# A change to a kernel

A Trainium2 kernel in raw Bass. Each change is traced through the code before it is run; then its result is given, and at the end why.

## The inputs

From the reference program:

~~~python
kernel_name = 'mk_gnn_resnorm_d2_gnn_r8_4ca959'
~~~

The reference program's inputs, by name, type and shape:

~~~text
x: float32 [1250, 512]
src: int32 [40000]
dst: int32 [40000]
edge_attr_64: float32 [40000, 64]
L0_gnn_ln1_g: float32 [512]
L0_gnn_ln1_b: float32 [512]
L0_gnn_Wl: float32 [512, 512]
L0_gnn_Wr: float32 [512, 512]
L0_gnn_att: float32 [8, 64]
L0_gnn_gat_bias: float32 [512]
L0_gnn_ln2_g: float32 [512]
L0_gnn_ln2_b: float32 [512]
L0_gnn_W1: float32 [512, 2048]
L0_gnn_b1: float32 [2048]
L0_gnn_W2: float32 [2048, 512]
L0_gnn_b2: float32 [512]
L1_gnn_W_e: float32 [64, 512]
L1_gnn_b_e: float32 [512]
L1_gnn_W1: float32 [512, 1024]
L1_gnn_b1: float32 [1024]
L1_gnn_g1: float32 [1024]
L1_gnn_beta1: float32 [1024]
L1_gnn_W2: float32 [1024, 512]
L1_gnn_b2: float32 [512]
L1_gnn_g2: float32 [512]
L1_gnn_beta2: float32 [512]
L1_gnn_eps: float32 []
~~~

## The kernel

This version passes the check below. Parts that the changes do not touch are left out, as marked.

~~~python
from contextlib import ExitStack
import numpy as np
import concourse.bass as bass
from concourse import mybir
P = 128
N, D, E = 1250, 512, 40000
H = 8
C = D // H
FC = D // P
ED = 64
F1 = 2048
F2 = 1024
NT = (N + P - 1) // P
NP = NT * P
LAST = N - (NT - 1) * P
TPG = 4
GE = TPG * P
NC = (E + GE - 1) // GE + 1
NG = NC - 1 + NT - 1
NG += -NG % 4
T = NG * TPG
UN = 2 * TPG
Q = NG // 2
GA = 4
QA = NG // GA
RW = D + H
EP = NC * GE
# ... lines 28 to 30 left out
KEY = 4096
CH = P // H
# ... lines 33 to 39 stand in the diff
F32 = mybir.dt.float32
FR = mybir.dt.float32r
BF = mybir.dt.bfloat16
I32 = mybir.dt.int32
AX = mybir.AxisListType.X
def need(eng, sem, n):
    if not isinstance(n, int) or n > 0:
        eng.wait_ge(sem, n)
def gnn_kernel(nc, x, src, dst, ea, ln1_g, ln1_b, Wl, Wr, att, gat_bias, ln2_g, ln2_b, W1, b1, W2, b2,
               W_e, b_e, V1, c1, g1, beta1, V2, c2, g2, beta2, eps, out):
    with ExitStack() as ctx:
        def sem(name):
            return ctx.enter_context(nc.semaphore(name))
        def dram(name, shape, dt=F32):
            return nc.dram_tensor(name, shape, dt).ap()
        src_pad, dst_pad = dram("src_pad", [EP], I32), dram("dst_pad", [EP], I32)
        ea_pad = dram("ea_pad", [EP, ED])
        e_scr = dram("e_scr", [2 * H, T * P])
        xl_tab, x2_tab = dram("xl_tab", [NP, RW]), dram("x2_tab", [NP, D])
        def put(region, name, shape, dt=F32):
            size = int(np.prod(shape[1:])) * (2 if dt == BF else 4)
            t = nc.alloc_sbuf_tensor_at(name, shape, dt, offset=region[0])
            region[0] += (size + 31) // 32 * 32
            return t
        base = [17408]
        ident = put(base, "ident", [P, P])
        iota = put(base, "iota", [P, P])
        iota_b, ident_b = put(base, "iota_b", [P, P], BF), put(base, "ident_b", [P, P], BF)
        ident_r = put(base, "ident_r", [P, P], FR)
        iota_i = put(base, "iota_i", [P, P], I32)
        ones = put(base, "ones", [P, P])
        x_sb = put(base, "x_sb", [P, NT, D])
# ... lines 72 to 77 stand in the diff
        src_idx = put(base, "src_idx", [P, T], I32)
        key = put(base, "key", [P, T])
# ... lines 80 to 85 stand in the diff
               ("beta1", beta1, F2 // P), ("c2", c2, FC), ("g2", g2, FC), ("beta2", beta2, FC))
        NPAR = sum(k for _, _, k in PAR)
# ... lines 88 to 91 left out
        par_at, at = {}, 0
# ... lines 93 to 109 left out
        cols = put(base, "cols", [P, 16])
        hT = put(base, "hT", [P, FC, NP])
        lo = base[0]
        ring = [lo]
        gat = put(ring, "gat", [P, UN, RW])
        zbuf = put(ring, "zbuf", [P, UN, RW])
# ... lines 116 to 118 left out
        onehot = put(ring, "onehot", [P, 2, TPG, P], FR)
# ... lines 120 to 122 left out
        hi = ring[0]
        ra = [hi]
# ... lines 125 to 127 left out
        rz = [ra_end]
# ... lines 129 to 133 left out
        rs = [lo]
        dst_i = put(rs, "dst_i", [P, E // 125], I32)
        dst_f = put(rs, "dst_f", [P, E // 125])
        rl = [rs[0]]
# ... lines 138 to 148 left out
        rs[0] = max(rs[0], rk[0])
        ngf, sf = put(rs, "ngf", [1, NG]), put(rs, "sf", [1, NG])
        ngb = put(rs, "ngb", [P, NG])
        xl_sb = put(rs, "xl_sb", [P, 2, RW])
        prod = put(rs, "prod", [P, D])
# ... lines 154 to 163 stand in the diff
        X2 = bwd
        assert rb[0] <= ra_end
        rowbuf = put(rb, "rowbuf", [1, 6, P])
        rw = [hi]
        W1_sb = put(rw, "W1_sb", [P, FC, F1])
        W2_sb = put(rw, "W2_sb", [P, F1 // P, D])
        rh = [lo]
        hid = put(rh, "hid", [P, F1 // P, D])
# ... lines 172 to 194 stand in the diff
        ps_bf = [ps[:, 6 + h, :].bitcast(BF) for h in range(2)]
        ps_row = [psf[:, 2 * s * D:2 * s * D + RW] for s in range(2)]
        names = """dst_in wqkv_in par_in par2_in bc_in pad_in ea_pad_in cst cstv cnt_ready rp_ready tab_ready ngb_ready chunk_ready
        lists_in lists_f listT lists_ready var_ready root_ready zt_ready ztT hT_ready xl_mm xr_mm xl_cp xr_cp xl_dve xr_dve
# ... lines 199 to 212 stand in the diff
        x_part = [sem(f"x_part{t}") for t in range(4)]
        x2_stored = [sem(f"x2_stored{t}") for t in range(4)]
        f1_bank = (2, 3, 6, 7)
        early_bank = (0, 1, 2, 3, 6, 7)
        pr_bank = (1, 3, 4, 5)
# ... lines 218 to 223 left out
        def _(sp):
# ... lines 225 to 227 left out
            sp.wait_ge(S["cst"], 1)
            sp.dma_start(x_sb[0:LAST, NT - 1, :], x[(NT - 1) * P:N, :]).then_inc(x_part[3], 16)
            sp.wait_ge(S["par_in"], 48)
# ... lines 231 to 236 stand in the diff
                         ea.rearrange("(a b) c -> a (b c)", a=k)).then_inc(S["ea_pad_in"], 16)
            for t in range(NT):
                sp.wait_ge(S["xl_cp"], t + 1)
                sp.wait_ge(S["xl_dve"], t + 1)
                sp.dma_start(xl_tab[t * P:(t + 1) * P, :], xl_sb[:, t % 2, :]).then_inc(xl_stored[t % 2], 16)
# ... lines 242 to 253 left out
            for j in range(F1 // P):
                sp.wait_ge(S["msg_ready"], (j + 1) * T // (F1 // P + 2))
                if j % 4 == 0:
                    sp.dma_start(W1_sb[:, j // 4, :], W1[j // 4 * P:(j // 4 + 1) * P, :]).then_inc(S["w_in"], 16)
                sp.dma_start(W2_sb[:, j, :], W2[j * P:(j + 1) * P, :]).then_inc(S["w_in"], 16)
            def store_table(t0, t1):
                for t in range(t0, t1):
                    sp.wait_ge(S["x2_ready"], t + 1)
                    sp.dma_start(x2_tab[t * P:(t + 1) * P, :], vrow[:, t % 4, :]).then_inc(x2_stored[t % 4], 16)
            store_table(0, NT - 2)
# ... lines 264 to 284 stand in the diff
                sp.dma_start(out[t * P:t * P + r, :], fin[0:r, t, :]).then_inc(out_stored[t % 2], 16)
            for half in out_stored:
                sp.wait_ge(half, NT // 2 * 16)
        @block.gpsimd
        def _(pool):
            g = nc.gpsimd
            g.memset(x_sb[:, NT - 1, :], 0.0).then_inc(S["cst"], 1)
# ... lines 292 to 295 left out
            g.memset(padz[:], 0.0).then_inc(S["cst"], 1)
# ... lines 297 to 302 stand in the diff
            pool.wait_ge(S["cst"], 12)
            for m, off in ((ident, 0), (shift_dn, H), (shift_up, -H)):
                g.affine_select(out=m[:], in_=m[:], compare_op=ALU.is_equal, fill=0.0, base=off,
                                pattern=[[-1, P]], channel_multiplier=1).then_inc(S["cst"], 1)
# ... lines 307 to 324 stand in the diff
                g.indirect_dma_start(
# ... lines 326 to 331 stand in the diff
                g.tensor_tensor(x_sb[:, t, :], x_sb[:, t, :], gb_bc[:], ALU.add).then_inc(S["xg_ready"], 1)
            g.tensor_tensor(b2_bc[:], b2_bc[:], gb_bc[:], ALU.subtract).then_inc(S["xg_ready"], 1)
            pool.wait_ge(S["lists_ready"], 2)
# ... lines 335 to 337 left out
            def gather_groups(q):
                for j in range(GA):
                    G, k0 = GA * q + j, j * TPG
# ... lines 341 to 345 left out
                    pool.sem_inc(S["gate"], 1)
                    for k in range(k0, k0 + TPG):
                        g.indirect_dma_start(
                            out=gat_a[:, k, :].bitcast(F32), out_offset=None, in_=xl_tab[:, :],
                            in_offset=bass.IndirectOffsetOnAxis(ap=idx_stage[:, k:k + 1], axis=0),
# ... lines 351 to 356 left out
            def gather_again(q):
                for j in range(GA):
                    G, k0 = GA * q + j, j * TPG
                    need(pool, S["agg_done"], TPG * (G - GA + 1))
                    pool.wait_ge(staged["c"], G + 1)
                    pool.sem_inc(S["gate"], 1)
                    for k in range(k0, k0 + TPG):
                        g.indirect_dma_start(
                            out=gat_c[:, k, :], out_offset=None, in_=xl_tab[:, :],
                            in_offset=bass.IndirectOffsetOnAxis(ap=idx_stage[:, k:k + 1], axis=0),
                        ).then_inc(gath["c"][k], 16)
            pool.wait_ge(S["es_hi"], H * 16)
            pool.wait_ge(S["es_lo"], H * 16)
            gather_again(0)
            pool.wait_ge(S["m_ready"], 1)
            g.memset(acc[:], 0.0).then_inc(S["acc_zero"], 1)
            with pool.Fori(1, QA) as q:
# ... lines 374 to 382 stand in the diff
            for j, (name, v, _) in enumerate(PAR):
# ... lines 384 to 467 left out
            for ch in range(3):
# ... lines 469 to 471 left out
                for f in range(F1 // P):
# ... lines 473 to 476 left out
                        affine_T(n + TPG, (n + TPG) % 2, S["z2T"], ln2gc, ln2bc, S["h2T_ready"])
# ... lines 478 to 518 stand in the diff
                             scale=bnsc[:, f:f + 1]).then_inc(ready, 1)
            n = 0
            early = F2 // P - 2
            for f in range(F2 // P):
                for ch in range(3):
                    w = min(D, N - ch * D)
                    act.wait_ge(S["u_mm"], n + 1)
# ... lines 526 to 553 left out
        def _(dve):
            v = nc.vector
            count = [0]
            def link(ins):
                count[0] += 1
                ins.then_inc(S["dvec"], 1)
                dve.wait_ge(S["dvec"], count[0])
# ... lines 561 to 610 left out
            def lists_by_tile():
                dve.wait_ge(S["listT"], 2)
                def by_tile(t_):
                    return t_[:].rearrange("p (g k) -> p g k", k=TPG)
                def from_lists(bank):
                    return ps[:, bank, 0:TPG * NG].rearrange("p (k g) -> p g k", k=TPG)
                ngb_t = ngb[:].unsqueeze(2).broadcast_to([P, NG, TPG])
                v.tensor_copy(by_tile(src_idx), from_lists(7)).then_inc(S["lists_ready"], 1)
# ... lines 619 to 622 left out
                link(v.tensor_scalar(key[:], key[:], 1.0, None, ALU.add))
                v.memset(cols[:], 0.0).then_inc(S["lists_ready"], 1)
                for b in range(CT):
# ... lines 626 to 631 stand in the diff
                v.tensor_copy(ident_r[:], ident[:])
                link(v.tensor_copy(ident_b[:], ident[:]))
# ... lines 634 to 670 left out
            for t in range(NT + 2):
# ... lines 672 to 676 left out
                if t >= 2:
# ... lines 678 to 682 left out
                    v.tensor_reduce(xl_sb[:, u % 2, D:RW], prod[:].rearrange("p (h c) -> p h c", h=H), AX,
                                    ALU.add).then_inc(S["xl_dve"], 1)
                    dve.wait_ge(S["xr_cp"], u + 1)
                    if u == NT - 1:
# ... lines 687 to 694 stand in the diff
                ramp, d = (iota_b, drel_b) if to is onehot_b else (iota, drel)
                v.tensor_tensor(to[:, h], ramp[:].unsqueeze(1).broadcast_to([P, TPG, P]),
                                d[:, bass.ds(TPG * G, TPG)].unsqueeze(2).broadcast_to([P, TPG, P]),
                                ALU.is_equal).then_inc(ready, 1)
# ... lines 699 to 702 left out
            def split_rows(q, first, last):
                for u in range(GA * FC):
# ... lines 705 to 709 left out
                    if c == 0:
                        k0 = u // FC * TPG
# ... lines 712 to 795 left out
            def add_sums(G, h, src_ps, width, done, agg):
                n = dve.value_load(ng_i[0:1, bass.ds(G, 1)], min_val=0, max_val=NT - 1)
                dve.wait_ge(agg, TPG * G + TPG)
                need(dve, done, G)
                v.tensor_tensor(acc[:, bass.ds(n, 1), 0:width], acc[:, bass.ds(n, 1), 0:width],
                                src_ps.unsqueeze(1), ALU.add).then_inc(done, 1)
# ... lines 802 to 850 left out
            def layer1_rows(t0, t1):
# ... lines 852 to 854 left out
                    v.tensor_tensor(x_sb[0:r, t, :], x_sb[0:r, t, :], ps[0:r, 4 + t % 2, :], ALU.add).then_inc(S["u_ready"], 1)
                dve.wait_ge(S["u_ready"], t1)
                ln_stats(lambda t: x_sb[:, t, :], t0, t1)
                for t in range(t0, t1):
                    i = ln_rows(x_sb[:, t, :], x_sb[:, t, :], t)
                link(i)
                for t in range(t0, t1):
# ... lines 862 to 912 stand in the diff
                    dve.wait_ge(cp, 3 * f + 3)
# ... lines 914 to 923 left out
                v.tensor_tensor(bnsh[:, fs], be_[:, fs], bnsh[:, fs], ALU.subtract).then_inc(S["bn_scaled"], 1)
# ... lines 925 to 947 left out
        def _(pe):
            tm = nc.tensor
# ... lines 950 to 952 left out
            def edge_counts():
# ... lines 954 to 959 left out
            def group_columns():
                pe.wait_ge(S["tab_ready"], 1)
                tm.matmul(ps[:, 6, 0:NG], ones[0:1, :], ngf[:], start=True, stop=True)
                tm.matmul(ps[0:NG, 6, NG:NG + 1], sf[:], ones[0:1, 0:1], start=True, stop=True).then_inc(S["ngb_ready"], 1)
            def group_lists():
                for j in range(2):
                    pe.wait_ge(S["lists_f"], j + 1)
# ... lines 967 to 978 stand in the diff
                    pe.wait_ge(S["zt_ready"], t + 1)
# ... lines 980 to 982 left out
                if t > 0:
# ... lines 984 to 987 left out
                    for w, bank, done in ((0, 2, S["xl_mm"]), (1, 4, S["xr_mm"])):
                        if u >= 2:
                            pe.wait_ge(S["xl_cp" if w == 0 else "xr_dve"], u - 1)
                        for c in range(FC):
# ... lines 992 to 997 stand in the diff
                    pe.wait_ge(S["hT_ready"], NT)
# ... lines 999 to 1010 left out
            def source_rows(i, q, u):
                c, k0 = u % FC, u // FC * TPG
# ... lines 1013 to 1033 left out
            def phase_a(q, first, last):
                for u in range(GA * FC):
# ... lines 1036 to 1040 left out
                    if u % FC == 0 and not (last and j == GA - 1):
                        onehot_T(GA * q + j + 1, 1 - j % 2)
            pe.wait_ge(S["lists_ready"], 2)
            pe.wait_ge(S["xr_dve"], NT)
# ... lines 1045 to 1050 stand in the diff
                phase_a(q, False, False)
            phase_a(QA - 1, False, True)
            for c in range(1, FC):
                scores(T - FC + c, NG - 1, 1, c)
            pe.wait_ge(S["e_out"], NG)
# ... lines 1056 to 1061 left out
            for way in range(2):
                shift = shift_dn if way == 0 else shift_up
                k0 = 3 + 6 * way
# ... lines 1065 to 1106 left out
            for ch in range(3):
# ... lines 1108 to 1119 left out
                for t in range(4 * ch, 4 * ch + (w + P - 1) // P):
                    r = min(P, N - t * P)
                    if t >= 2:
                        pe.wait_ge(S["u_ready"], t - 1)
                    for f in range(F1 // P):
                        if t == 4 * ch:
                            pe.wait_ge(S["hid_ready"], ch * (F1 // P) + f + 1)
# ... lines 1127 to 1185 stand in the diff
                    w = min(D, N - ch * D)
                    if n >= 4:
                        pe.wait_ge(S["u_cp"], n - 3)
                    for c in range(FC):
                        m = tm.matmul(ps[:, f1_bank[n % 4], 0:w], V1_sb[:, c, f * P:(f + 1) * P], hT[:, c, ch * D:ch * D + w],
                                      start=(c == 0), stop=(c == FC - 1))
# ... lines 1192 to 1198 stand in the diff
                    if n >= 2:
                        pe.wait_ge(S["y_cp"], n - 1)
                    for k in range(F2 // P):
                        if n == 0:
                            pe.wait_ge(S["sT_ready"], k + 1)
# ... lines 1204 to 1245 left out
~~~

## The check

Each version is built for the chip and then run in the instruction-level simulator with its race detector on. The run must end, and the outputs must be finite and agree with the reference within bounds. A version can fail by a data race, a semaphore race, a deadlock, NaN or inf, wrong values, a read of memory that it has not written, or a refusal by the build. The simulator fills memory that was never written with NaN and refuses most reads of bytes that still belong to an earlier tile.

## Change 1, to the kernel above

~~~diff
--- before.py
+++ after.py
@@ -33,7 +33,17 @@
 CT = T // CH
 CL = CT * P
 BIG = 2.0 ** 100
-MS = 224
+WD = 64
+NW = NP // WD
+CE = 2 * P
+NC2 = (E + CE - 1) // CE
+NG2 = NC2 + NW - 1
+HG = NG2 // 2
+T2 = 2 * NG2
+SB = D // 2
+RING = 16
+SUM_BANK = (0, 2, 7)
+assert NG2 % 2 == 0 and HG <= P and (NC2 + 1) * CE <= EP and RING % 2 == 0
 LN_EPS = 1e-5
 ALU = mybir.AluOpType
 ACT = mybir.ActivationFunctionType
@@ -72,6 +82,7 @@
         acc = put(base, "acc", [P, NT, RW])
         runs = nc.alloc_sbuf_tensor_at("runs", [P, CL + 16], F32, offset=base[0] - (NT * RW * 4 + 31) // 32 * 32)
         assert CL + 16 <= NT * RW
+        e_at = base[0]
         e_all = put(base, "e_all", [P, T * H])
         drel = put(base, "drel", [P, T])
         drel_b = put(base, "drel_b", [P, T], BF)
@@ -80,6 +91,10 @@
         ng_i = put(base, "ng_i", [1, NG], I32)
         s_i = put(base, "s_i", [1, NG], I32)
         chunk_i = put(base, "chunk_i", [NG, 1], I32)
+        src2 = put(base, "src2", [P, T2], I32)
+        drel2 = put(base, "drel2", [P, T2])
+        win_i = put(base, "win_i", [1, NG2], I32)
+        off_i = put(base, "off_i", [1, NG2], I32)
         idx_stage = put(base, "idx_stage", [P, GA * TPG], I32)
         PAR = (("ln1_g", ln1_g, FC), ("ln1_b", ln1_b, FC), ("att", att.rearrange("h c -> (h c)"), FC),
                ("ln2_g", ln2_g, FC), ("ln2_b", ln2_b, FC), ("b1", b1, F1 // P), ("c1", c1, F2 // P), ("g1", g1, F2 // P),
@@ -154,10 +169,24 @@
         pads_i = put(rs, "pads_i", [4, NPAD // 4], I32)
         padz_i = put(rs, "padz_i", [4, NPAD // 4], I32)
         padz = put(rs, "padz", [PADP, NPAD * ED // PADP])
+        fl_i = put(rs, "fl_i", [1, 2 * NC2 - 1], I32)
+        flw = put(rs, "flw", [1, 2, NC2 + 1])
+        gxdv = put(rs, "gxdv", [1, 2, NC2 + 1])
+        gcol_i, gcol = put(rs, "gcol_i", [P, 2], I32), put(rs, "gcol", [P, 2])
+        gcmp2 = put(rs, "gcmp2", [HG, 2, NC2 + 1])
+        chunk2 = put(rs, "chunk2", [HG, 2])
+        chunk2_i = put(rs, "chunk2_i", [HG, 2], I32)
+        win2 = put(rs, "win2", [HG, 2])
+        winf = put(rs, "winf", [1, NG2])
+        winb = put(rs, "winb", [P, NG2])
+        rx = [e_at]
+        lst2_i = put(rx, "lst2_i", [HG, 2, 2, CE], I32)
+        lst2_f = put(rx, "lst2_f", [HG, 2, 2, CE])
+        assert rx[0] <= e_at + T * H * 4
         lst_i = put(rl, "lst_i", [NG, 2, GE], I32)
         lst_f = put(rl, "lst_f", [NG, 2, GE])
         dcol = put(rl, "dcol", [P, T])
-        assert max(rl[0], rs[0]) <= hi, (rl[0], rs[0], hi)
+        assert rl[0] <= hi, (rl[0], hi)
         rb = [hi]
         X, fwd, bwd = (put(rb, n, [P, CL]) for n in ("X", "fwd", "bwd"))
         perm = fwd
@@ -172,23 +201,27 @@
         lnz = put(rh, "lnz", [P, 2, D])
         vrow = put(rh, "vrow", [P, 4, D])
         assert rh[0] <= hi
-        rv = [hi]
-        V1_sb = put(rv, "V1_sb", [P, FC, F2])
-        rd = [rv[0]]
-        uT = put(rv, "uT", [P, F2 // P, NP])
-        ea_g = put(rd, "ea_g", [P, 2, TPG * ED])
-        ea_hl = put(rd, "ea_hl", [P, 2, TPG, 2 * ED], FR)
-        eaT = put(rd, "eaT", [P, 2, GE], FR)
+        rd = [hi]
+        acc2 = put(rd, "acc2", [P, NW, SB])
+        ea_g = put(rd, "ea_g", [P, 4, 2 * ED])
+        ea_hl = put(rd, "ea_hl", [P, 2, 2, 2 * ED], FR)
+        eaT = put(rd, "eaT", [P, 2, CE], FR)
         We2 = put(rd, "We2", [P, D])
         We_hi, We_lo = put(rd, "We_hi", [P, D], FR), put(rd, "We_lo", [P, D], FR)
         assert rd[0] <= hi + FC * F1 * 4
-        m_hi, m_lo = put(rd, "m_hi", [P, 4, MS], FR), put(rd, "m_lo", [P, 4, MS], FR)
+        rv = [hi + FC * F1 * 4]
+        V1_sb = put(rv, "V1_sb", [P, FC, F2])
+        V2_sb = put(rv, "V2_sb", [P, F2 // P, D])
+        rg = [lo]
+        rows2 = put(rg, "rows2", [P, RING, D])
+        onehot2 = put(rg, "onehot2", [P, 4, 2, WD])
+        assert rg[0] <= hi
         rv2 = [lo]
-        yT = put(rv2, "yT", [P, FC, NP])
-        fin = put([hi], "fin", [P, NT, D])
-        V2_sb = put(rv2, "V2_sb", [P, F2 // P, D])
+        uT = put(rv2, "uT", [P, F2 // P, NP])
+        fin = put([lo], "fin", [P, NT, D])
+        yT = put([hi], "yT", [P, FC, NP])
         assert rv2[0] <= hi, (rv2[0], hi)
-        end = max(r[0] for r in (ra, rz, rb, rw, rv, rd))
+        end = max(r[0] for r in (ra, rz, rb, rw, rv, rd, rs))
         assert end <= 229344, (lo, hi, end)
         ps = ctx.enter_context(nc.psum_tensor("ps", [P, 8, D], F32))
         psf = ps[:].rearrange("p b n -> p (b n)")
@@ -199,14 +232,16 @@
         ot_p ot_ready o_ready xr_staged t_done hi_ready lo_ready sc_done e_out slin_ready xg_ready es_hi es_lo
         perm_ready permk_ready kT xk_p k_ready xs_ready colp_p colp rowp rowv carry_p carry_c m_ready ex_ready exT ex_back
         o2_ready msg_ready agg_done acc_done acc_zero w_in z2_ready z2T h2T_ready f1_mm hid_ready f2_mm u_ready
-        x2_ready we_in We_ready v2_in ea_hi ea_split ea_p ea_ready tw_done t_ready m2_ready m2_rest o3_ready ag2_done acc2_done v_in hhT_p hhT_ready
-        u_mm u_cp bn_scaled sT_ready y_mm y_cp yT_ready yb_p yb_last v_ready v_last fin_ready
+        x2_ready we_in We_ready v2_in ea_hi ea_split ea_p ea_ready tw_done t_ready m2_ready o3_ready ag2_done acc2_done v_in
+        ends_in ends_ready bc2_p cols2_ready row2_p row2_ready tab2_ready gcol_in scl_ready wb_p lists2_in lists2_f list2T lists2_ready
+        acc2_in hh_p hh_a hh_v u_mm u_cp bn_scaled sT_ready y_mm y_cp yT_ready yb_p yb_last v_ready v_last fin_ready
         gate dvec par_T par_ready""".split()
         S = {n: sem(n) for n in names}
-        gath = {ph: [sem(f"gath_{ph}{i}") for i in range(GA * TPG if ph == "a" else UN)] for ph in "ad"}
+        gath = {"a": [sem(f"gath_a{i}") for i in range(GA * TPG)]}
+        gath["d"] = gath["a"]
         gath["c"] = gath["a"]
-        staged = {ph: sem(f"staged_{ph}") for ph in "acd"}
-        ea_in = [sem(f"ea_in{i}") for i in range(2)]
+        staged = {ph: sem(f"staged_{ph}") for ph in "ac"}
+        ea_in = [sem(f"ea_in{i}") for i in range(4)]
         est_stored = [sem(f"est_stored{i}") for i in range(2)]
         xl_stored = [sem(f"xl_stored{i}") for i in range(2)]
         out_stored = [sem(f"out_stored{i}") for i in range(2)]
@@ -231,6 +266,10 @@
             sp.dma_start(Wlr[:, 0], Wl.rearrange("(c p) n -> p c n", p=P)).then_inc(S["wqkv_in"], 16)
             sp.dma_start(Wlr[:, 1], Wr.rearrange("(c p) n -> p c n", p=P)).then_inc(S["wqkv_in"], 16)
             sp.dma_start(dst_i[0:125, :], dst.rearrange("(p f) -> p f", p=125)).then_inc(S["dst_in"], 16)
+            sp.dma_start(fl_i[0:1, 0:NC2 - 1], dst[0:(NC2 - 1) * CE].rearrange("(c e) -> e c", e=CE)[0:1, :], allow_slow_non_contiguous=True).then_inc(S["ends_in"], 16)
+            sp.dma_start(fl_i[0:1, NC2 - 1:NC2], dst[(NC2 - 1) * CE:(NC2 - 1) * CE + 1].unsqueeze(0)).then_inc(S["ends_in"], 16)
+            sp.dma_start(fl_i[0:1, NC2:], dst[0:(NC2 - 1) * CE].rearrange("(c e) -> e c", e=CE)[CE - 1:CE, :],
+                         allow_slow_non_contiguous=True).then_inc(S["ends_in"], 16)
             sp.wait_ge(S["wqkv_in"], 32)
             k = 320
             sp.dma_start(ea_pad[0:E, :].rearrange("(a b) c -> a (b c)", a=k),
@@ -264,21 +303,36 @@
             sp.wait_ge(S["f1_mm"], 3 * F1 // P)
             for half in range(2):
                 sp.dma_start(We2[half * ED:(half + 1) * ED, :], W_e[:, :]).then_inc(S["we_in"], 16)
-            sp.dma_start(V1_sb[:], V1.rearrange("(c p) n -> p c n", p=P)).then_inc(S["v_in"], 16)
             sp.wait_ge(S["ea_pad_in"], 16)
             sp.wait_ge(S["pad_in"], 5 * 16)
-            def edge_features(q):
-                for h in range(2):
-                    need(sp, S["ea_split"], 2 * q + h - 1)
-                    s = sp.value_load(s_i[0:1, bass.ds(2 * q + h, 1)], min_val=0, max_val=EP - GE)
-                    sp.dma_start(ea_g[:, h, :].rearrange("p (k c) -> p k c", k=TPG),
-                                 ea_pad[bass.ds(s, GE), :].rearrange("(k p) c -> p k c", p=P)).then_inc(ea_in[h], 16)
-            edge_features(0)
+            def edge_features(G):
+                if G >= 4:
+                    sp.wait_ge(S["ea_split"], G - 3)
+                s = sp.value_load(off_i[0:1, G:G + 1], min_val=0, max_val=EP - CE)
+                sp.dma_start(ea_g[:, G % 4, :].rearrange("p (k c) -> p k c", k=2),
+                             ea_pad[bass.ds(s, CE), :].rearrange("(k p) c -> p k c", p=P)).then_inc(ea_in[G % 4], 16)
+            def by_window(t0, t1):
+                for b in range(2):
+                    for hh in range(2):
+                        sp.dma_start(acc2[b * WD:(b + 1) * WD, 2 * t0 + hh:2 * t1:2, :],
+                                     acc[hh * WD:(hh + 1) * WD, t0:t1, b * SB:(b + 1) * SB]).then_inc(S["acc2_in"], 16)
+            for G in range(4):
+                edge_features(G)
+            sp.wait_ge(S["scl_ready"], 1)
+            by_window(0, NT - 2)
             store_table(NT - 2, NT)
-            with sp.Fori(1, Q) as q:
-                edge_features(q)
-            sp.wait_ge(S["acc2_done"], NG)
-            sp.dma_start(V2_sb[:], V2.rearrange("(c p) n -> p c n", p=P)).then_inc(S["v2_in"], 16)
+            for t in range(NT - 2, NT):
+                sp.wait_ge(S["scl_ready"], t - NT + 4)
+                by_window(t, t + 1)
+            sp.wait_ge(S["u_ready"], NT)
+            for G in range(4, NG2):
+                edge_features(G)
+                if G % 8 == 0 and G // 8 <= FC:
+                    c = G // 8 - 1
+                    sp.dma_start(V1_sb[:, c, :], V1[c * P:(c + 1) * P, :]).then_inc(S["v_in"], 16)
+                if G % 8 == 0 and FC < G // 8 <= FC + F2 // P:
+                    c = G // 8 - 1 - FC
+                    sp.dma_start(V2_sb[:, c, :], V2[c * P:(c + 1) * P, :]).then_inc(S["v2_in"], 16)
             for t in range(NT):
                 r = P if t < NT - 1 else LAST
                 sp.wait_ge(S["fin_ready"], t + 1)
@@ -297,6 +351,7 @@
             g.iota(iota_i[:], pattern=[[1, P]], base=0, channel_multiplier=0).then_inc(S["cst"], 1)
             g.iota(bounds_i[:], pattern=[[P, 16]], base=0, channel_multiplier=0).then_inc(S["cst"], 1)
             g.iota(iotaK_i[:], pattern=[[GE, P]], base=0, channel_multiplier=0).then_inc(S["cst"], 1)
+            g.iota(gcol_i[:], pattern=[[HG, 2]], base=0, channel_multiplier=1).then_inc(S["gcol_in"], 1)
             g.memset(ident[:], 1.0).then_inc(S["cst"], 1)
             g.memset(shift_dn[:], 1.0).then_inc(S["cst"], 1)
             g.memset(shift_up[:], 1.0).then_inc(S["cst"], 1)
@@ -307,18 +362,6 @@
             for t_, a in ((att_bc, att.rearrange("h c -> (h c)")), (gb_bc, gat_bias), (b2_bc, b2), (be_bc, b_e)):
                 g.dma_start(t_[:], a.partition_broadcast(P)).then_inc(S["bc_in"], 16)
             g.dma_start(epsc[:], eps.partition_broadcast(P)).then_inc(S["bc_in"], 16)
-            def gather(q, ph, table, width, consumed, step):
-                for k0 in range(0, UN, step):
-                    need(pool, consumed, UN * q + k0 + step - UN)
-                    g.tensor_copy(idx_stage[:, k0:k0 + step],
-                                  src_idx[:, bass.ds(UN * q + k0, step)]).then_inc(staged[ph], 1)
-                    pool.wait_ge(staged[ph], UN // step * q + k0 // step + 1)
-                    pool.sem_inc(S["gate"], 1)
-                    for k in range(k0, k0 + step):
-                        g.indirect_dma_start(
-                            out=gat[:, k, 0:width], out_offset=None, in_=table[:, :],
-                            in_offset=bass.IndirectOffsetOnAxis(ap=idx_stage[:, k:k + 1], axis=0),
-                        ).then_inc(gath[ph][k], 16)
             pool.wait_ge(S["chunk_ready"], 1)
             pool.wait_ge(S["pad_in"], 5 * 16)
             for j, lst in enumerate((dst_pad, src_pad)):
@@ -326,6 +369,13 @@
                     out=lst_i[:, j, :], out_offset=None, in_=lst.rearrange("(c n) -> c n", n=GE),
                     in_offset=bass.IndirectOffsetOnAxis(ap=chunk_i[:, 0:1], axis=0),
                 ).then_inc(S["lists_in"], 16)
+            pool.wait_ge(S["cols2_ready"], 1)
+            for b in range(2):
+                for j, lst in enumerate((dst_pad, src_pad)):
+                    g.indirect_dma_start(
+                        out=lst2_i[:, b, j, :], out_offset=None, in_=lst.rearrange("(c n) -> c n", n=CE),
+                        in_offset=bass.IndirectOffsetOnAxis(ap=chunk2_i[:, b:b + 1], axis=0),
+                    ).then_inc(S["lists2_in"], 16)
             pool.wait_ge(S["zt_ready"], NT)
             pool.wait_ge(S["bc_in"], 5 * 16)
             for t in range(NT):
@@ -374,9 +424,15 @@
                 gather_again(q)
             for j in range(4):
                 pool.wait_ge(x2_stored[j], len(range(j, NT, 4)) * 16)
-            gather(0, "d", x2_tab, D, S["t_ready"], 2)
-            with pool.Fori(1, Q) as q:
-                gather(q, "d", x2_tab, D, S["t_ready"], 2)
+            pool.sem_inc(S["gate"], 1)
+            for t in range(T2):
+                if t >= RING:
+                    pool.wait_ge(S["ag2_done"], t - RING + 1)
+                    pool.sem_inc(S["gate"], 1)
+                g.indirect_dma_start(
+                    out=rows2[:, t % RING, :], out_offset=None, in_=x2_tab[:, :],
+                    in_offset=bass.IndirectOffsetOnAxis(ap=src2[:, t:t + 1], axis=0),
+                ).then_inc(gath["d"][t % RING], 16)
         @block.scalar
         def _(act):
             a = nc.scalar
@@ -478,41 +534,35 @@
                     n += 1
                     if ch == 2 and f == F1 // P // 2:
                         root(rstd[:, 0:NT - 2])
-            def edge_hi(G, h):
-                act.wait_ge(ea_in[h], 16 * (G // 2) + 16 if isinstance(G, int) else 8 * (G - h) + 16)
+            def edge_hi(G):
+                act.wait_ge(ea_in[G % 4], 16 * (G // 4) + 16)
                 need(act, S["ea_p"], G - 1)
-                a.copy(ea_hl[:, h, :, 0:ED], ea_g[:, h, :].rearrange("p (k c) -> p k c", k=TPG)).then_inc(S["ea_hi"], 1)
-            def edge_T(G, h):
+                a.copy(ea_hl[:, G % 2, :, 0:ED], ea_g[:, G % 4, :].rearrange("p (k c) -> p k c", k=2)).then_inc(S["ea_hi"], 1)
+            def edge_T(G):
                 act.wait_ge(S["ea_p"], G + 1)
-                need(act, S["tw_done"], TPG * (G - 2) + TPG)
-                a.copy(eaT[:, h, :], ps[:, 6, :]).then_inc(S["ea_ready"], 1)
-            def messages(q, first, last):
-                for u in range(UN):
-                    i, G, h = UN * q + u, 2 * q + u // TPG, u // TPG
-                    if u % TPG == 0 and not (last and h == 1):
-                        edge_T(G + 1, 1 - h)
-                    if u % TPG == 0 and not last:
-                        edge_hi(G + 2, h)
-                    act.wait_ge(S["t_ready"], i + 1)
-                    need(act, S["ag2_done"], i - 3)
-                    cols_ = slice(MS if u % TPG else 0, D)
-                    if u % TPG:
-                        a.activation(m_hi[:, u % 4, :], zbuf[:, u % 4, 0:MS], ACT.Relu)
-                    a.activation(zbuf[:, 4 + u % 4, cols_], zbuf[:, u % 4, cols_], ACT.Relu).then_inc(S["m2_ready"], 1)
+                need(act, S["tw_done"], 2 * (G - 2) + 2)
+                a.copy(eaT[:, G % 2, :], ps[:, 6, G % 2 * CE:G % 2 * CE + CE]).then_inc(S["ea_ready"], 1)
             act.wait_ge(S["we_in"], 32)
             a.copy(We_hi[:], We2[:]).then_inc(S["We_ready"], 1)
-            edge_hi(0, 0)
-            edge_hi(1, 1)
+            edge_hi(0)
+            edge_hi(1)
             for t in range(NT - 2, NT):
                 root(rstd[:, t:t + 1])
-            edge_T(0, 0)
-            messages(0, True, False)
-            with act.Fori(1, Q - 1) as q:
-                messages(q, False, False)
-            messages(Q - 1, False, True)
-            for t in range(NT):
-                act.wait_ge(S["hhT_p"], t + 1)
-                a.copy(hT[:, :, t * P:(t + 1) * P], ps[:, t % 2, :].rearrange("p (c n) -> p c n", c=FC)).then_inc(S["hhT_ready"], 1)
+            edge_T(0)
+            edge_hi(2)
+            edge_T(1)
+            for t in range(T2):
+                G = t // 2
+                act.wait_ge(S["t_ready"], t + 1)
+                a.activation(rows2[:, t % RING, :], rows2[:, t % RING, :], ACT.Relu).then_inc(S["m2_ready"], 1)
+                if t % 2 == 0 and G + 3 < NG2:
+                    edge_hi(G + 3)
+                if t % 2 == 1 and G + 2 < NG2:
+                    edge_T(G + 2)
+            for r in range(NW // 4):
+                act.wait_ge(S["hh_p"], 2 * r + 1)
+                a.copy(hT[:, 0::2, r * 4 * WD:(r + 1) * 4 * WD].rearrange("p b (w d) -> p b w d", w=4),
+                       ps[:, 0, :].rearrange("p (w b d) -> p b w d", w=4, b=2)).then_inc(S["hh_a"], 1)
             def silu(t_, f, n, ready):
                 act.wait_ge(S["bn_scaled"], n)
                 a.activation(t_[:, f, 0:N], t_[:, f, 0:N], ACT.Silu, bias=bnsh[:, f:f + 1],
@@ -626,6 +676,55 @@
                     i = v.tensor_copy(permk[:, b * P:(b + 1) * P].rearrange("p (j h) -> p j h", j=CH),
                                       key[:].rearrange("p (j b) -> p b j", b=CT)[:, b, :].unsqueeze(2).broadcast_to([P, CH, H]))
                 i.then_inc(S["permk_ready"], 1)
+            def window_rows():
+                link(v.memset(flw[:], float(NW - 1)))
+                link(v.memset(gxdv[:, 0, 0:1], 0.0))
+                dve.wait_ge(S["ends_in"], 48)
+                link(v.tensor_scalar(fl_i[:], fl_i[:], 6, None, ALU.arith_shift_right))
+                v.tensor_copy(flw[:, 0, 0:NC2], fl_i[:, 0:NC2])
+                link(v.tensor_copy(flw[:, 1, 0:NC2 - 1], fl_i[:, NC2:]))
+                pairs, none = gcmp2[0:1, 0, 0:NC2], gcmp2[0:1, 1, 0:NC2]
+                link(v.memset(none, 0.0))
+                link(v.scalar_tensor_tensor(pairs, flw[:, 1, 0:NC2], 1.0, flw[:, 0, 0:NC2], ALU.add, ALU.subtract))
+                link(v.tensor_tensor_scan(gxdv[:, 0, 1:], pairs, none, 0.0, ALU.add, ALU.add))
+                link(v.tensor_tensor(flw[:, 1], flw[:, 0], gxdv[:, 0], ALU.subtract))
+                v.tensor_copy(gxdv[:, 1, 0:1], flw[:, 1, 0:1])
+                v.tensor_tensor(gxdv[:, 1, 1:], flw[:, 1, 1:], flw[:, 1, 0:NC2], ALU.subtract).then_inc(S["ends_ready"], 1)
+            def window_columns():
+                dve.wait_ge(S["gcol_in"], 1)
+                link(v.tensor_copy(gcol[:], gcol_i[:]))
+                dve.wait_ge(S["bc2_p"], 1)
+                def over_groups(j):
+                    at = P + j * (NC2 + 1)
+                    return ps[0:HG, 6, at:at + NC2 + 1].unsqueeze(1).broadcast_to([HG, 2, NC2 + 1])
+                link(v.tensor_tensor(gcmp2[:], over_groups(0), gcol[0:HG].unsqueeze(2).broadcast_to([HG, 2, NC2 + 1]), ALU.is_le))
+                link(v.tensor_reduce(chunk2[:], gcmp2[:], AX, ALU.add))
+                link(v.tensor_scalar(chunk2[:], chunk2[:], -1.0, None, ALU.add))
+                v.tensor_copy(chunk2_i[:], chunk2[:]).then_inc(S["cols2_ready"], 1)
+                link(v.tensor_tensor(gcmp2[:], gcmp2[:], over_groups(1), ALU.mult))
+                link(v.tensor_reduce(win2[:], gcmp2[:], AX, ALU.add))
+                link(v.tensor_tensor(win2[:], win2[:], gcol[0:HG], ALU.add))
+                v.tensor_scalar(win2[:], win2[:], float(NW - 1), None, ALU.min).then_inc(S["cols2_ready"], 1)
+            def window_tables():
+                dve.wait_ge(S["row2_p"], 1)
+                v.tensor_scalar(off_i[:], ps[0:1, 7, NG2:2 * NG2], float(CE), None, ALU.mult).then_inc(S["tab2_ready"], 1)
+                v.tensor_copy(win_i[:], ps[0:1, 7, 0:NG2]).then_inc(S["tab2_ready"], 1)
+                v.tensor_copy(winf[:], ps[0:1, 7, 0:NG2]).then_inc(S["row2_ready"], 1)
+            def window_spread():
+                dve.wait_ge(S["wb_p"], 1)
+                link(v.tensor_copy(winb[:], ps[:, 6, P:P + NG2]))
+            def lists2_in():
+                dve.wait_ge(S["lists2_in"], 64)
+                v.tensor_copy(lst2_f[:], lst2_i[:]).then_inc(S["lists2_f"], 1)
+            def lists2_by_tile():
+                dve.wait_ge(S["list2T"], 1)
+                def by_tile(t_):
+                    return t_[:].rearrange("p (g k) -> p k g", k=2)
+                def from_lists(bank):
+                    return ps[:, bank, 0:T2].rearrange("p (k g) -> p k g", k=2)
+                v.tensor_copy(by_tile(src2), from_lists(7)).then_inc(S["lists2_ready"], 1)
+                link(v.scalar_tensor_tensor(by_tile(drel2), winb[:].unsqueeze(1).broadcast_to([P, 2, NG2]), -float(WD),
+                                            from_lists(6), ALU.mult, ALU.add))
             def score_vectors():
                 dve.wait_ge(S["cst"], 15)
                 v.tensor_copy(iota_b[:], iota[:])
@@ -687,8 +786,9 @@
                         dve.wait_ge(S["cst"], 3)
                     v.tensor_tensor(xr_lo[:, u, :], ps[:, 4 + u % 2, :], xr_hi[:, u, :].bitcast(F32),
                                     ALU.subtract).then_inc(S["xr_dve"], 1)
-                for at_, step in ((3, tables_of_tiles), (4, tables_of_groups), (6, group_columns), (8, lists_in),
-                                  (9, lists_by_tile)):
+                for at_, step in ((3, tables_of_tiles), (3, window_rows), (4, tables_of_groups), (5, window_columns),
+                                  (6, group_columns), (7, window_tables), (8, window_spread), (8, lists_in),
+                                  (9, lists_by_tile), (10, lists2_in), (11, lists2_by_tile)):
                     if t == at_:
                         step()
             def build_onehot(G, h, ready, to):
@@ -862,51 +962,53 @@
                     if t >= 4:
                         dve.wait_ge(x2_stored[t % 4], 16 * (t // 4))
                     v.tensor_tensor(vrow[:, t % 4, :], x_sb[:, t, :], be_bc[:], ALU.add).then_inc(S["x2_ready"], 1)
-                link(v.tensor_scalar(acc[:, t0:t1, 0:D], x_sb[:, t0:t1, :], cols[:, 15:16], None, ALU.mult))
+                v.tensor_scalar(acc[:, t0:t1, 0:D], x_sb[:, t0:t1, :], cols[:, 15:16], None, ALU.mult).then_inc(S["scl_ready"], 1)
             layer1_rows(0, NT - 2)
-            def edge_rest(G, h):
+            def edge_rest(G):
                 dve.wait_ge(S["ea_hi"], G + 1)
-                v.tensor_tensor(ea_hl[:, h, :, ED:2 * ED], ea_g[:, h, :].rearrange("p (k c) -> p k c", k=TPG),
-                                ea_hl[:, h, :, 0:ED].bitcast(F32), ALU.subtract).then_inc(S["ea_split"], 1)
-            def message_rest(i, u):
-                dve.wait_ge(S["m2_ready"], i + 1)
-                v.scalar_tensor_tensor(m_lo[:, u % 4, :], zbuf[:, u % 4, 0:MS], 0.0, m_hi[:, u % 4, :].bitcast(F32),
-                                       ALU.max, ALU.subtract).then_inc(S["m2_rest"], 1)
-            def edge_sum(q, first, last):
-                for u in range(UN):
-                    i, G, h = UN * q + u, 2 * q + u // TPG, u // TPG
-                    dve.wait_ge(gath["d"][u], 16 * q + 16)
-                    dve.wait_ge(S["tw_done"], i + 1)
-                    if u % TPG:
-                        need(dve, S["m2_rest"], (TPG - 1) * G + u % TPG - TPG + 1)
-                    else:
-                        need(dve, S["m2_ready"], i - 3)
-                    v.tensor_tensor(zbuf[:, u % 4, 0:D], gat[:, u, 0:D], ps[:, pr_bank[u % 4], :], ALU.add).then_inc(S["t_ready"], 1)
-                    if (u - 2) % TPG and not (first and u < 2):
-                        message_rest(i - 2, (u - 2) % UN)
-                    if u % TPG == 0 and not last:
-                        edge_rest(G + 2, h)
-                    if u % TPG == 3 and not (first and h == 0):
-                        add_sums(G - 1, 1 - h, ps[:, 2 * (1 - h), :], D, S["acc2_done"], S["ag2_done"])
-                    if u % TPG == 3 and not (last and h == 1):
-                        need(dve, S["ag2_done"], TPG * G)
-                        build_onehot(G + 1, 1 - h, S["o3_ready"], onehot)
+                v.tensor_tensor(ea_hl[:, G % 2, :, ED:2 * ED], ea_g[:, G % 4, :].rearrange("p (k c) -> p k c", k=2),
+                                ea_hl[:, G % 2, :, 0:ED].bitcast(F32), ALU.subtract).then_inc(S["ea_split"], 1)
+            def window_onehot(G):
+                need(dve, S["ag2_done"], 2 * (G - 4) + 2)
+                v.tensor_tensor(onehot2[:, G % 4], iota[:, 0:WD].unsqueeze(1).broadcast_to([P, 2, WD]),
+                                drel2[:, 2 * G:2 * G + 2].unsqueeze(2).broadcast_to([P, 2, WD]),
+                                ALU.is_equal).then_inc(S["o3_ready"], 1)
+            def add_window(G):
+                w = dve.value_load(win_i[0:1, G:G + 1], min_val=0, max_val=NW - 1)
+                dve.wait_ge(S["ag2_done"], 2 * G + 2)
+                if G:
+                    dve.wait_ge(S["acc2_done"], G)
+                v.tensor_tensor(acc2[:, bass.ds(w, 1), :], acc2[:, bass.ds(w, 1), :],
+                                ps[:, SUM_BANK[G % 3], 0:SB].unsqueeze(1), ALU.add).then_inc(S["acc2_done"], 1)
             dve.wait_ge(S["We_ready"], 1)
             v.tensor_tensor(We_lo[:], We2[:], We_hi[:].bitcast(F32), ALU.subtract).then_inc(S["We_ready"], 1)
-            edge_rest(0, 0)
-            edge_rest(1, 1)
+            edge_rest(0)
+            edge_rest(1)
             for t in range(NT - 2, NT):
                 layer1_rows(t, t + 1)
             for j in range(4):
                 dve.wait_ge(x2_stored[j], len(range(j, NT, 4)) * 16)
-            build_onehot(0, 0, S["o3_ready"], onehot)
-            edge_sum(0, True, False)
-            with dve.Fori(1, Q - 1) as q:
-                edge_sum(q, False, False)
-            edge_sum(Q - 1, False, True)
-            message_rest(T - 2, UN - 2)
-            message_rest(T - 1, UN - 1)
-            add_sums(NG - 1, 1, ps[:, 2, :], D, S["acc2_done"], S["ag2_done"])
+            window_onehot(0)
+            window_onehot(1)
+            edge_rest(2)
+            dve.wait_ge(S["acc2_in"], 12 * 16)
+            for t in range(T2):
+                G = t // 2
+                dve.wait_ge(gath["d"][t % RING], 32 * QA + 16 * (t // RING) + 16)
+                dve.wait_ge(S["tw_done"], t + 1)
+                v.tensor_tensor(rows2[:, t % RING, :], rows2[:, t % RING, :], ps[:, pr_bank[t % 4], :], ALU.add).then_inc(S["t_ready"], 1)
+                if t % 2 == 0 and G + 3 < NG2:
+                    edge_rest(G + 3)
+                if t % 2 == 0 and G + 2 < NG2:
+                    window_onehot(G + 2)
+                if t % 2 == 1 and G >= 2:
+                    add_window(G - 2)
+            add_window(NG2 - 2)
+            add_window(NG2 - 1)
+            for r in range(NW // 4):
+                dve.wait_ge(S["hh_p"], 2 * r + 2)
+                v.tensor_copy(hT[:, 1::2, r * 4 * WD:(r + 1) * 4 * WD].rearrange("p b (w d) -> p b w d", w=4),
+                              ps[:, 1, :].rearrange("p (w b d) -> p b w d", w=4, b=2)).then_inc(S["hh_v"], 1)
             def bn(data, f0, f1, cp, g_, be_):
                 fs = slice(f0, f1)
                 for f in range(f0, f1):
@@ -967,12 +1069,36 @@
                     for k in range(TPG):
                         m = tm.transpose(ps[:, 6 + j, k * NG:(k + 1) * NG], lst_f[:, j, k * P:(k + 1) * P], ident[0:NG, 0:NG])
                     m.then_inc(S["listT"], 1)
+            def window_starts():
+                pe.wait_ge(S["ends_ready"], 1)
+                tm.matmul(ps[:, 6, P:P + 2 * (NC2 + 1)], ones[0:1, :], gxdv[:].rearrange("p j c -> p (j c)"), start=True,
+                          stop=True).then_inc(S["bc2_p"], 1)
+            def window_rows():
+                pe.wait_ge(S["cols2_ready"], 2)
+                for j, col in enumerate((win2, chunk2)):
+                    for b in range(2):
+                        m = tm.matmul(ps[0:1, 7, j * NG2 + b * HG:j * NG2 + (b + 1) * HG], col[:, b:b + 1], ident[0:HG, 0:HG],
+                                      start=True, stop=True)
+                m.then_inc(S["row2_p"], 1)
+            def window_spread():
+                pe.wait_ge(S["row2_ready"], 1)
+                tm.matmul(ps[:, 6, P:P + NG2], ones[0:1, :], winf[:], start=True, stop=True).then_inc(S["wb_p"], 1)
+            def lists2():
+                pe.wait_ge(S["lists2_f"], 1)
+                pe.wait_ge(S["lists_ready"], 2)
+                for j in range(2):
+                    for k in range(2):
+                        for b in range(2):
+                            at = k * NG2 + b * HG
+                            m = tm.transpose(ps[:, 6 + j, at:at + HG], lst2_f[:, b, j, k * P:(k + 1) * P], ident[0:HG, 0:HG])
+                m.then_inc(S["list2T"], 1)
             def transpose_rows(o, i):
                 for c in range(FC):
                     m = tm.transpose(o[:, c * P:(c + 1) * P], i[:, c * P:(c + 1) * P], ident[:])
                 return m
             for t in range(NT + 1):
-                for at_, step in ((3, edge_counts), (6, group_columns), (9, group_lists)):
+                for at_, step in ((3, edge_counts), (5, window_starts), (6, group_columns), (7, window_rows),
+                                  (8, window_spread), (9, group_lists)):
                     if t == at_:
                         step()
                 if t < NT:
@@ -992,6 +1118,7 @@
                             m = tm.matmul(ps[:, bank + u % 2, :], hT[:, c, u * P:(u + 1) * P], Wlr[:, w, c, :],
                                           start=(c == 0), stop=(c == FC - 1))
                         m.then_inc(done, 1)
+            lists2()
             pe.wait_ge(S["permk_ready"], 1)
             for b in range(6):
                 if b < 2:
@@ -1045,6 +1172,7 @@
             pe.wait_ge(S["xr_cp"], NT)
             pe.wait_ge(S["xl_dve"], NT)
             pe.wait_ge(S["cstv"], 3)
+            pe.wait_ge(S["lists2_ready"], 1)
             onehot_T(0, 0)
             phase_a(0, True, False)
             with pe.Fori(1, QA - 1) as q:
@@ -1127,59 +1255,54 @@
                         m = tm.matmul(ps[0:r, 4 + t % 2, :], hid[:, f, (t - 4 * ch) * P:(t - 4 * ch) * P + r], W2_sb[:, f, :],
                                       start=(f == 0), stop=(f == F1 // P - 1))
                     m.then_inc(S["f2_mm"], 1)
-            def edge_T(G, h):
+            def edge_T(G):
                 pe.wait_ge(S["ea_split"], G + 1)
-                need(pe, S["ea_ready"], G)
-                for k in range(TPG):
-                    m = tm.transpose(ps[:, 6, k * P:(k + 1) * P].bitcast(FR), ea_hl[:, h, k, :], ident_r[:])
+                need(pe, S["ea_ready"], G - 1)
+                for k in range(2):
+                    at = G % 2 * CE + k * P
+                    m = tm.transpose(ps[:, 6, at:at + P].bitcast(FR), ea_hl[:, G % 2, k, :], ident_r[:])
                 m.then_inc(S["ea_p"], 1)
-            def edge_project(i, u, G, h):
-                k = u % TPG
+            def edge_project(t):
+                G, k = t // 2, t % 2
                 if k == 0:
                     pe.wait_ge(S["ea_ready"], G + 1)
-                need(pe, S["t_ready"], i - 3)
+                need(pe, S["t_ready"], t - 3)
                 for part, tab in enumerate((We_hi, We_lo)):
-                    m = tm.matmul(ps[:, pr_bank[u % 4], :], eaT[:, h, k * P:(k + 1) * P], tab[:], start=(part == 0), stop=(part == 1))
+                    m = tm.matmul(ps[:, pr_bank[t % 4], :], eaT[:, G % 2, k * P:(k + 1) * P], tab[:], start=(part == 0), stop=(part == 1))
                 m.then_inc(S["tw_done"], 1)
-            def sum_messages(i, u, G, h):
-                k = u % TPG
+            def sum_messages(t):
+                G, k = t // 2, t % 2
                 if k == 0:
                     pe.wait_ge(S["o3_ready"], G + 1)
-                    need(pe, S["acc2_done"], G - 1)
-                pe.wait_ge(S["m2_ready"], i + 1)
-                o, w = ps[:, 2 * h, :], onehot[:, h, k, :]
-                if k == 0:
-                    tm.matmul(o, w.bitcast(F32), zbuf[:, 4 + u % 4, 0:D], start=True, stop=False).then_inc(S["ag2_done"], 1)
-                    return
-                tm.matmul(o[:, MS:D], w.bitcast(F32), zbuf[:, 4 + u % 4, MS:D], start=False, stop=False)
-                pe.wait_ge(S["m2_rest"], (TPG - 1) * G + k)
-                tm.matmul(o[:, 0:MS], w, m_hi[:, u % 4, :], start=False, stop=False)
-                tm.matmul(o[:, 0:MS], w, m_lo[:, u % 4, :], start=False, stop=(k == TPG - 1)).then_inc(S["ag2_done"], 1)
-            def phase_d(q, first, last):
-                for u in range(UN):
-                    i, G, h = UN * q + u, 2 * q + u // TPG, u // TPG
-                    if not (last and h == 1):
-                        edge_project(i + TPG, u, G + 1, 1 - h)
-                    if u % TPG == 1 and not last:
-                        edge_T(G + 2, h)
-                    sum_messages(i, u, G, h)
-            edge_T(0, 0)
-            edge_T(1, 1)
+                    need(pe, S["acc2_done"], G - 2)
+                pe.wait_ge(S["m2_ready"], t + 1)
+                for b in range(2):
+                    m = tm.matmul(ps[b * WD:(b + 1) * WD, SUM_BANK[G % 3], 0:SB], onehot2[:, G % 4, k, :],
+                                  rows2[:, t % RING, b * SB:(b + 1) * SB], start=(k == 0), stop=(k == 1))
+                m.then_inc(S["ag2_done"], 1)
+            edge_T(0)
+            edge_T(1)
             pe.wait_ge(S["u_ready"], NT)
             pe.wait_ge(S["We_ready"], 2)
-            for u in range(TPG):
-                edge_project(u, u, 0, 0)
-            phase_d(0, True, False)
-            with pe.Fori(1, Q - 1) as q:
-                phase_d(q, False, False)
-            phase_d(Q - 1, False, True)
-            pe.wait_ge(S["acc2_done"], NG)
-            for t in range(NT):
-                if t >= 2:
-                    pe.wait_ge(S["hhT_ready"], t - 1)
-                transpose_rows(ps[:, t % 2, :], acc[:, t, :]).then_inc(S["hhT_p"], 1)
-            pe.wait_ge(S["v_in"], 16)
-            pe.wait_ge(S["hhT_ready"], NT)
+            for t in range(3):
+                edge_project(t)
+            for t in range(T2):
+                if t % 2 == 0 and t // 2 + 2 < NG2:
+                    edge_T(t // 2 + 2)
+                if t + 3 < T2:
+                    edge_project(t + 3)
+                sum_messages(t)
+            pe.wait_ge(S["acc2_done"], NG2)
+            for r in range(NW // 4):
+                need(pe, S["hh_a"], r)
+                need(pe, S["hh_v"], r)
+                for j in range(2):
+                    for w in range(4):
+                        m = tm.transpose(ps[:, j, w * P:(w + 1) * P], acc2[:, 4 * r + w, j * P:(j + 1) * P], ident[:])
+                    m.then_inc(S["hh_p"], 1)
+            pe.wait_ge(S["v_in"], 16 * FC)
+            pe.wait_ge(S["hh_a"], NW // 4)
+            pe.wait_ge(S["hh_v"], NW // 4)
             n = 0
             for f in range(F2 // P):
                 for ch in range(3):
@@ -1192,7 +1315,7 @@
                     m.then_inc(S["u_mm"], 1)
                     n += 1
             n = 0
-            pe.wait_ge(S["v2_in"], 16)
+            pe.wait_ge(S["v2_in"], 16 * (F2 // P))
             for f in range(FC):
                 for ch in range(3):
                     w = min(D, N - ch * D)
~~~

### Trace

1. The diff in order.
- Constants: WD=64, NW=20, CE=256, NC2=157, NG2=176, HG=88, T2=352, SB=256, RING=16, SUM_BANK=(0,2,7).
- SBUF: src2, drel2, win_i, off_i; table scratch on `rs`; lst2 on e_all; acc2 and smaller ea buffers at hi; V1 and V2 at hi+32768; rows2 and onehot2 at lo; uT, fin and yT move.
- Semaphores: new table semaphores, acc2_in, hh_*; ea_in has four; gath "d" aliases "a".
- SP: chunk ends, edge_features unrolled, by_window, V1/V2 in slices.
- Pool: gcol_i, lst2 gathers, ring gather.
- ACT: edge_hi, edge_T on halves of bank 6, in-place Relu, hT copies.
- DVE: table steps at t=3,5,7,8,10,11; onehot2, add_window, hT copies.
- PE: window_starts (bank 6), window_rows (bank 7), window_spread (bank 6), lists2 (6, 7), edge_T halves, half-width sums, hh transposes.

2. Space at hi. acc2 is 20·256·4 = 20480. ea_g, ea_hl, eaT, We2, We_hi and We_lo are 2048 each, 12288 together. The sum is 32768, equal to `hi + FC*F1*4`. V1 and V2 add 16384 each, reaching hi+65536, where W2_sb ended. rows2+onehot2 is 34816, and uT is 40960. The passing assert on hid+lnz+vrow (45056) shows both fit below hi. The full `rs` sum has left-out lines.

3. Tables. fl_i holds 157 firsts and 156 lasts; three DMAs give ends_in 48, the value awaited. pairs = last+1−first, with 19 as the final last; the scan total is at most 157+19 = 176. Padding groups pick chunk 157, whose end is 158·256 = 40448 ≤ 40960. Their window is 19−total+G, capped at 19. The indices hold.

4. Is off_i read by SP before it is written? No printed line waits on tab2_ready. The DVE write precedes the winf copy on the strict FIFO queue; that copy raises row2_ready. PE waits for it before later work, and SP waits for `f1_mm` 48. That chain orders the read.

5. lst2 over e_all: lst2_i and lst2_f are 4096 each, 8192 against 11264 bytes. PE waits for `lists2_ready` before phase A, after the transposes have read lst2_f. This closes for the printed users.

6. Early PSUM bank 6. PE at t=5 writes columns 128..443 and raises bc2_p. DVE at the end of t=5 runs `over_groups(0)` and `over_groups(1)` on bank 6. PE at t=6 starts with group_columns: `pe.wait_ge(S["tab_ready"], 1)`, then a matmul into `ps[:, 6, 0:NG]`. Does anything hold that matmul behind window_columns? tab_ready belongs to the t=4 table step. PE's t=5 body uses zt_ready 6 and, for u=4, xr_dve 3; both can be raised before the t=5 step. cols2_ready is first awaited by PE at t=7. No printed wait orders them. Columns are disjoint (0..87 against 128..443), but bank and quadrants are shared.

7. The other early uses. window_rows on bank 7 waits `cols2_ready` 2. window_spread on bank 6 waits row2_ready, after DVE's group_columns at t=6. group_lists waits lists_f, after DVE's window_spread. lists2 waits lists2_f, raised after lists_by_tile. These are ordered.

8. Bank 6 in the last phase. PE writes `at = G % 2 * CE + k * P` with `need(pe, S["ea_ready"], G - 1)`. ACT reads `ps[:, 6, G % 2 * CE:G % 2 * CE + CE]` after `act.wait_ge(S["ea_p"], G + 1)`.
First trip: PE edge_T(0) fills columns 0..255, raising ea_p to 1. PE edge_T(1) waits ea_split 2 and no ea_ready. ACT's edge_T(0) needs only ea_p 1. DVE supplies ea_split 2 from edge_rest(1), which waits for ea_hi 2. ACT's edge_hi(1) needs no ea_p, so it never waits on PE. Thus ACT can read 0..255 while PE writes 256..511.
Middle trip G=10: PE waits ea_ready 9, so copies 0..8 are done. ACT's copy 9 starts at ea_p 10, which PE has already raised. Copy 9 on half 1 and transpose 10 on half 0 are unordered. Last trip G=175 has the same gap with copy 174.

9. Does another chain close the middle trip? PE at t=16 runs edge_T(10), needing ea_split 11. DVE's edge_rest(10) needs ea_hi 11. ACT issues edge_hi(10) at t=14 and edge_T(9) at t=15, so ea_hi 11 precedes copy 9. PE's last edge_project before that point is t=18, group 9, issued at t=15, and it waits `ea_ready` 10. That does complete copy 9 before edge_T(10). The claim in step 8 for the middle and last trips is therefore wrong.
The same test for G=2: PE's prologue projects t=0,1,2; t=2 waits ea_ready 2, so copies 0 and 1 are done before edge_T(2). Only the first trip remains: edge_T(0) and edge_T(1) are adjacent, with no project between them.

10. Can another wait close edge_T(1) against copy 0? ACT runs edge_hi(0), edge_hi(1), two root calls, then copy 0. PE's edge_T(1) waits ea_split 2, raised after ea_hi 2 and before the DVE rows the roots serve. That does not make copy 0 finish first. In the reverse direction copy 0 waits for ea_p 1, not 2. The root calls' internal waits are left out, but they serve rows whose statistics DVE computes after edge_rest(1); nothing printed there consumes ea_p 2. Copy 0 and edge_T(1) stay unordered, though in time the roots may push copy 0 later. The Trainium skill's PSUM page says two engines on one bank and quadrant collide even at disjoint columns, and asks for a guard by bank.

11. Sum banks: PE needs acc2_done G−2 before reusing bank G%3, so group G−3 has been added. The projection banks 1,3,4,5 wait `t_ready` t−3 and are disjoint from 0,2,7.

12. Rings and progress. gath["d"] begins at 2·22·16 = 704 and DVE waits 704+16·(t//16)+16. Pool waits `ag2_done` t−15 before reusing a slot. SP waits ea_split G−3, one DMA per ea_in slot. acc2_in gets 3·4·16 = 192, as awaited. V1 arrives at G=8..32 and V2 at G=40..96, giving 64 and 128. PE at t=2G needs ea_split G+3 from DVE's t=2G−2; no cycle appears.

13. Final layout: acc2 partitions are b·64+d and columns j·128, so `hT[:, 0::2]` takes j=0 and `hT[:, 1::2]` takes j=1. PE waits hh_a and hh_v before reusing banks 0 and 1. fin over uT depends on left-out final lines.

14. Ranking: the earliest fault is PE group_columns against DVE window_columns in bank 6, with no printed order. The second is PE edge_T(1) against ACT copy 0 in bank 6. Both have disjoint bytes, so the outcome rests on bank-level checking, which the check counts as a race. A bank conflict is the forecast; the arithmetic and counts otherwise look sound.

Verdict before the run: it fails with a data race (chance of passing: 36 in 100).

### Result

The version failed with a data race.

~~~text
PsumBankConflict: PSUM bank conflict (core 0): DVE READ(ps) and the earlier PE WRITE(ps) both use PSUM bank 6, partitions 0-31, and nothing orders them: the earlier instruction is PE instruction #70 and engine DVE is only synchronized with PE instructions through #56.
Prior Instruction I-14506 :  PE Matmult out=[dt.float32@ps_set+3160:[[4096, 88], [1, 1]]] in=[dt.float32@ones_55_set:[[128, 1], [1, 1]], dt.float32@sf_121_set:[[88, 1], [1, 88]]] start_tensor_calc=True stop_tensor_calc=True tile_size=(32, 128) tile_position=(0, 0)  update:S[ngb_ready]++1
Current Instruction I-7810 : DVE TensorTensor wait:S[bc2_p]>=1 out=[dt.float32@gcmp2_133_set:[[316, 88], [1, 316]]] in=[dt.float32@ps_set+3200:[[4096, 88], [0, 2], [1, 158]], dt.float32@gcol_132_set:[[2, 88], [1, 2], [0, 158]]] op=AluOpType.is_le  update:S[dvec]++1
~~~

## Trying a fix

Step 6 found this. PE #70 is the `sf` matmul of `group_columns` (3160 = 6*512+88). The DVE `is_le` at 3200, waiting on `bc2_p`, belongs to `window_columns`. PE needs `cols2_ready` 2. Step 8's first trip repeats the slip.

~~~diff
--- before.py
+++ after.py
@@ -723,7 +723,7 @@
                 def from_lists(bank):
                     return ps[:, bank, 0:T2].rearrange("p (k g) -> p k g", k=2)
-                v.tensor_copy(by_tile(src2), from_lists(7)).then_inc(S["lists2_ready"], 1)
                 link(v.scalar_tensor_tensor(by_tile(drel2), winb[:].unsqueeze(1).broadcast_to([P, 2, NG2]), -float(WD),
                                             from_lists(6), ALU.mult, ALU.add))
+                v.tensor_copy(by_tile(src2), from_lists(7)).then_inc(S["lists2_ready"], 1)
             def score_vectors():
                 dve.wait_ge(S["cst"], 15)
@@ -1062,4 +1062,5 @@
             def group_columns():
                 pe.wait_ge(S["tab_ready"], 1)
+                pe.wait_ge(S["cols2_ready"], 2)
                 tm.matmul(ps[:, 6, 0:NG], ones[0:1, :], ngf[:], start=True, stop=True)
                 tm.matmul(ps[0:NG, 6, NG:NG + 1], sf[:], ones[0:1, 0:1], start=True, stop=True).then_inc(S["ngb_ready"], 1)
@@ -1120,4 +1121,5 @@
                         m.then_inc(done, 1)
             lists2()
+            pe.wait_ge(S["lists2_ready"], 1)
             pe.wait_ge(S["permk_ready"], 1)
             for b in range(6):
@@ -1258,5 +1260,5 @@
             def edge_T(G):
                 pe.wait_ge(S["ea_split"], G + 1)
-                need(pe, S["ea_ready"], G - 1)
+                need(pe, S["ea_ready"], G)
                 for k in range(2):
                     at = G % 2 * CE + k * P
~~~

`cols2_ready` 2 follows both bank 6 reads, and DVE's t=5 needs only PE work through t=5. `ea_ready` G holds `edge_T(1)` behind copy 0; later trips already have that order. `lists2_ready` now follows both list reads and precedes the permutation transposes. The risks are a wait cycle through left-out lines, an overlap of the longer `rs` scratch with buffers at `hi`, or another hidden race. Chance of passing: 66 in 100.

The patched version passed the check.

The patched version passed, which bears out the `cols2_ready` wait; it was not run on a chip. The patch cures the fault and gives up `group_columns` overlapping `window_columns`, and `edge_T(1)` overlapping copy 0. The `ea_ready` line and the `lists2_ready` order were not tested alone, and the latter rests on left-out bank numbers. The `lists2_ready` wait before `onehot_T(0, 0)` now repeats an earlier one.

## Why change 1 failed

The rule comes from the Trainium skill's page on PSUM: accesses by two engines to one bank and quadrant must be ordered, even at disjoint columns. Before the change no `window_columns` read bank 6 between the tables and `group_columns`, so the `tab_ready` wait was enough there.

On a chip. A chip can be harmed too: the skill page reports `PSUM_COLLISION`, with wrong data for colliding readers, if the two overlap in time. Whether they overlap there is not run.

The trace in hindsight. Step 6 decided it. Its "Columns are disjoint (0..87 against 128..443)" is false in the first range: the second matmul also writes column NG = 88, so it is 0..88, still disjoint. Step 8's "Copy 9 on half 1 and transpose 10 on half 0 are unordered" is false, as step 9 found: the `edge_project` call for t=18 waits for `ea_ready` 10 first. The same goes for step 8's last trip.

The result settles the bank-level doubt in step 14. The second fault named there, `edge_T(1)` against copy 0, was never reported by a run, since the first one ended it. The patched version lacks it: `need(pe, S["ea_ready"], G)` holds `edge_T(1)` behind copy 0.

Step 7 did not ask what follows `lists2`: in the failing version `lists2_ready` rose before the `drel2` read of bank 6. Whether that was a fault depends on left-out lines. Steps 2, 5, 10 and 13 lean partly on such lines too.

To carry over. When a new step parks its result in spare columns of a PSUM bank that another step uses, find the wait that holds each next PE write to that bank and quadrant behind the other engine's last read, ignoring column numbers.
